# A change to a kernel

A Trainium2 kernel in raw Bass. Each change is traced through the code before it is run; then its result is given, and at the end why.

## The inputs

From the reference program:

~~~python
kernel_name = 'mk_xattn_ffn_d1_seqx_r8_a23d23'
~~~

The reference program's inputs, by name, type and shape:

~~~text
x: float32 [32, 64, 128]
ctx_1024: float32 [32, 64, 128]
fside_BxSx3_0: float32 [32, 64, 3]
L0_xattn_Wq: float32 [128, 128]
L0_xattn_bq: float32 [128]
L0_xattn_Wk: float32 [128, 128]
L0_xattn_bk: float32 [128]
L0_xattn_Wv: float32 [128, 128]
L0_xattn_bv: float32 [128]
L0_xattn_Wo: float32 [128, 128]
L0_xattn_bo: float32 [128]
L0_xattn_dist_emb: float32 [33, 16]
L0_ffn_gate_wi: float32 [128, 512]
L0_ffn_gate_bi: float32 [512]
L0_ffn_gate_wo: float32 [512, 128]
L0_ffn_gate_bo: float32 [128]
L0_ffn_exp_wi: float32 [8, 128, 512]
L0_ffn_exp_bi: float32 [8, 512]
L0_ffn_exp_wo: float32 [8, 512, 128]
L0_ffn_exp_bo: float32 [8, 128]
~~~

## The kernel

This version passes the check below. Parts that the changes do not touch are left out, as marked.

~~~python
from contextlib import ExitStack
import numpy as np
import concourse.bass as bass
from concourse import mybir
F32 = mybir.dt.float32
BF16 = mybir.dt.bfloat16
I32 = mybir.dt.int32
U32 = mybir.dt.uint32
ALU = mybir.AluOpType
ACT = mybir.ActivationFunctionType
AX = mybir.AxisListType
P = 128
SELU_ALPHA = 1.6732632423543772
SELU_SCALE = 1.0507009873554805
EPS = 1e-5
TWO_ONES = float(np.array([0x3F803F80], np.uint32).view(np.float32)[0])
MAX_DIST = 5.0
CAND = 32
CAP = 128
PRODUCTS = [(0, 0), (0, 1), (0, 2), (1, 0), (1, 1), (2, 0)]
def build(nc, x, ctx_in, pos, Wq, bq, Wk, bk, Wv, bv, Wo, bo, emb, g_wi, g_bi, g_wo, g_bo, e_wi, e_bi, e_wo, e_bo, out):
    B, L, D = x.shape
    BINS1, H = emb.shape
    NB = BINS1 - 1
    HD = D // H
    T = B * L // P
    F = g_wi.shape[1]
    FC = F // P
    E = e_wi.shape[0]
    NG = 4
    TG = T // NG
    GTOK = TG * P
    BG = GTOK // L
    JB = P // NB
    IB = L // JB
    HP = H // 2
    NPR = len(PRODUCTS)
    PR_ROWS = 2 * NPR * HD
    BR = 2 * 3
    KR = PR_ROWS + BR
    VW = 2 * HD + 2
    SC = HD ** -0.5
    SLOTS = E * CAP
    NC = T * CAND // P
    XWW = 3 * D + 4 * E
    MAXRI = T * CAND // CAP
    assert (L, D, NB, HD, P // CAND, CAP) == (64, P, 32, 8, TG, P)
    st = ExitStack()
    with st:
        def dram(name, shape, dt):
            return nc.dram_tensor(name, shape, dt, kind="Internal").ap()
        def sb(name, shape, dt, where=st):
            return where.enter_context(nc.sbuf_tensor(name, shape, dt))
        def sem(name):
            return st.enter_context(nc.semaphore(name))
        part_dram = {s: dram(f"part_dram_{s}", [P, NPR, B * L], BF16) for s in "qk"}
        bins_dram = dram("bins_dram", [T, JB, IB, 2, L], BF16)
        X = sb("X", [P, T, D], F32)
# ... lines 59 to 78 left out
        XW = sb("XW", [P, T, XWW], BF16)
# ... lines 80 to 87 left out
        CX = sb("CX", [P, T, D], F32, ab)
        XN = sb("XN", [P, 2, TG, D], F32, ab)
        XCT = sb("XCT", [P, 4, GTOK], F32, ab)
        XT, CT = XCT[:, 0:2, :], XCT[:, 2:4, :]
# ... lines 92 to 95 left out
        KS = sb("KS", [KR, 2, HP, 2, GTOK], BF16, ab)
        QS = sb("QS", [KR, 2, HP, GTOK], BF16, ab)
        rest = sb("rest", [P, GTOK], F32, ab)
        parts = {s: sb(f"parts_{s}", [P, 2, 3, GTOK], BF16, ab) for s in "qk"}
        VD = sb("VD", [P, B, HP, VW], F32, ab)
        BB = sb("BB", [P, 4, IB * P], BF16, ab)
        OH = sb("OH", [P, 2, IB * P], BF16, ab)
# ... lines 103 to 107 left out
        BD = sb("BD", [P, 3, H, JB], BF16, ab)
# ... lines 109 to 111 left out
        PR = CX[:, :, :].rearrange("p (a t) (h k) -> p a (t h) k", a=2, k=L)
        PT = XCT[:, :, :].rearrange("p (a b) (c n) -> p a (b c) n", a=2, n=P)
        mx = sb("mx", [P, 2, H], F32, ab)
        rsum = sb("rsum", [P, H], F32, ab)
        AO = sb("AO", [P, 2, D], F32, ab)
        AOT = sb("AOT", [P, 2, P], F32, ab)
# ... lines 118 to 127 left out
        GT1 = sb("GT1", [P, T, P], BF16)
        XC = sb("XC", [P, NC, XWW], BF16)
        OC = sb("OC", [P, NC, D], F32)
        OCr = sb("OCr", [P, NC, D], F32)
        OC3 = sb("OC3", [P, 3, NC, D], BF16)
        G2 = sb("G2", [P, NC, SLOTS], BF16)
        XN2T = sb("XN2T", [P, T * P], F32)
        SG = sb("SG", [P, 2, FC, GTOK], F32)
        GE = sb("GE", [P, 2, GTOK], F32)
        GR = sb("GR", [P, 2, GTOK], F32)
        LG = sb("LG", [P, TG, D], F32)
# ... lines 139 to 146 left out
        Wr = sb("Wr", [P, T, E], F32)
        Ub = sb("Ub", [P, T], BF16)
        rank = sb("rank", [P, T], F32)
        cnt = sb("cnt", [P, E + 2], F32)
        cnt_i = sb("cnt_i", [P, 2], I32)
        slot = sb("slot", [P, NC, E], F32)
        GT2 = sb("GT2", [P, NC, E, P], BF16)
        XG = sb("XG", [P, SLOTS], F32)
        he = sb("he", [P, 2, FC, CAP], F32)
        hr = sb("hr", [P, 2, FC, CAP], F32)
        SE = sb("SE", [P, E, FC, CAP], F32)
        eb_exp = sb("eb_exp", [P, E, FC], F32)
        eb_lin = sb("eb_lin", [P, E, FC], F32)
        memc = sb("memc", [P, NC, E], BF16)
        wsl = sb("wsl", [P, E], F32)
        Yr = sb("Yr", [P, 2, 2, D], F32)
        Y3 = sb("Y3", [P, 3, E, D], BF16)
        pair = [st.enter_context(nc.psum_tensor(f"pair{i}", [P, 1024], F32)) for i in range(4)]
        bank = [pair[i // 2][:, 512 * (i % 2):512 * (i % 2) + 512] for i in range(8)]
        SPS = [bank[0], bank[1], bank[2], bank[3]]
        PTP = [bank[4], bank[5]]
        OPS, MPS = bank[6], bank[7]
        YB = [OPS, MPS, PTP[1], OPS]
        NY = len(YB)
        LGB = [PTP[0], PTP[1], MPS, SPS[0]]
        d_pos, bins_done, d_binw, oh_done, q_parts, k_parts, s_mm, pool_c = map(sem, (
            "d_pos", "bins_done", "d_binw", "oh_done", "q_parts", "k_parts", "s_mm", "pool_c"))
        pool_const, d_out, var_done, rstd_done, d_small, xn_done, xb_done = map(sem, (
            "pool_const", "d_out", "var_done", "rstd_done", "d_small", "xn_done", "xb_done"))
        var2_done, rstd2_done, d_watt, d_tab, ct_tr, k_mm, v_mm, ct_ev = map(sem, (
            "var2_done", "rstd2_done", "d_watt", "d_tab", "ct_tr", "k_mm", "v_mm", "ct_ev"))
        k_hi, v_ev, xt_tr, q_mm, xt_ev, q_hi, bcol_ready, df_done = map(sem, (
            "k_hi", "v_ev", "xt_tr", "q_mm", "xt_ev", "q_hi", "bcol_ready", "df_done"))
        f_done, sq_done, d2_clamped, sqrt_done, near_done, edge_done, ge_done, d_gate = map(sem, (
            "f_done", "sq_done", "d2_clamped", "sqrt_done", "near_done", "edge_done", "ge_done", "d_gate"))
        d_ew, ao_tr, wo_mm, aot_ev, sub_done, exp_done, pv_mm, p_tr = map(sem, (
            "d_ew", "ao_tr", "wo_mm", "aot_ev", "sub_done", "exp_done", "pv_mm", "p_tr"))
        pt_ev, n2_tr, n2_ev, consts2, h_mm, sg_done, cnt_done, xc_mm = map(sem, (
            "pt_ev", "n2_tr", "n2_ev", "consts2", "h_mm", "sg_done", "cnt_done", "xc_mm"))
        xc_ev, g1_tr, xg_mm, xg_ev, g2_tr, gt2_ev, eh_mm = map(sem, (
            "xc_ev", "g1_tr", "xg_mm", "xg_ev", "g2_tr", "gt2_ev", "eh_mm"))
        se_done, he_done, dve_c, bd_zero, wq_scaled, k_r, q_r, bd_ready = map(sem, (
            "se_done", "he_done", "dve_c", "bd_zero", "wq_scaled", "k_r", "q_r", "bd_ready"))
        x2_done, mv2_done, n2_done, ao_done, lg_mm, lg_ev, rank_mm, cnt_half = map(sem, (
            "x2_done", "mv2_done", "n2_done", "ao_done", "lg_mm", "lg_ev", "rank_mm", "cnt_half"))
        dve_outer, g1_done, slot_mm, dve_inner, g2_done, ws_mm = map(sem, (
            "dve_outer", "g1_done", "slot_mm", "dve_inner", "g2_done", "ws_mm"))
        wsl_done, hr_done, y_mm, yb_done, y3_done, sc_mm, oc3_done = map(sem, (
            "wsl_done", "hr_done", "y_mm", "yb_done", "y3_done", "sc_mm", "oc3_done"))
        shift_done, p0_done, p1_done, p2_done, x2r_done, eb_mm, eb_row = map(sem, (
            "shift_done", "p0_done", "p1_done", "p2_done", "x2r_done", "eb_mm", "eb_row"))
        mem_mm, mem_ev, y0_done, yr_done, gt1_ev, eo_scaled, g1_zero, vs_done, w3_done = map(sem, (
            "mem_mm", "mem_ev", "y0_done", "yr_done", "gt1_ev", "eo_scaled", "g1_zero", "vs_done", "w3_done"))
        gb_mm, gb_ready, back_mm, d_watt2, d_bo, base_ready, base_rows = map(sem, (
            "gb_mm", "gb_ready", "back_mm", "d_watt2", "d_bo", "base_ready", "base_rows"))
        rsum_done, stats_done, vd_zero = map(sem, ("rsum_done", "stats_done", "vd_zero"))
        d_cx = [sem(f"d_cx{g}") for g in range(NG)]
        d_x = [sem(f"d_x{g}") for g in range(NG)]
        x_back = [sem(f"x_back{q}") for q in range(NC)]
        d_bb = [sem(f"d_bb{i}") for i in range(4)]
        d_part = {s: [sem(f"d_{s}part{i}") for i in range(2)] for s in "qk"}
        d_stack = {s: [sem(f"d_{s}stack{i}") for i in range(2)] for s in "qk"}
        STORES = 3
        STACKS = {"k": 2, "q": 1}
        def chain(eng, s, first=0):
            n = [0]
            def link(ins):
                n[0] += 1
                ins.then_inc(s, 1)
                eng.wait_ge(s, first + n[0])
            return link, n
        xt_dram = x.rearrange("b l d -> (b l) d").rearrange("(t p) d -> p t d", p=P)
        cx_dram = ctx_in.rearrange("b l d -> (b l) d").rearrange("(t p) d -> p t d", p=P)
# ... lines 220 to 222 left out
        tiles = lambda g: slice(TG * g, TG * (g + 1))
        block = st.enter_context(nc.Block())
        @block.sync
        def _(sp):
# ... lines 227 to 231 left out
            for g in range(NG):
                sp.dma_start(X[:, tiles(g), :], xt_dram[:, tiles(g), :]).then_inc(d_x[g], 16)
            def store_bins():
                sp.wait_ge(bins_done, 1)
                for b2 in range(2):
                    sp.dma_start(bins_dram[:, :, :, b2, :].rearrange("t j i m -> (j i) t m"), binv[b2 * L:(b2 + 1) * L, :, :]).then_inc(d_binw, 16)
            def spread_bins(t):
                if t == 0:
                    sp.wait_ge(d_binw, 32)
                if t >= 4:
                    sp.wait_ge(oh_done, t - 3)
                sp.dma_start(BB[:, t % 4, :], bins_dram[t].rearrange("j i b m -> j (i b m)").unsqueeze(1).broadcast_to([JB, NB, IB * P])
                             ).then_inc(d_bb[t % 4], 16)
            def store_parts(s, g):
                sp.wait_ge({"q": q_parts, "k": k_parts}[s], g + 1)
                now = slice(GTOK * g, GTOK * (g + 1))
                dst, src = part_dram[s][:, :, now], parts[s][:, g % 2]
                for first, last in ((0, 3), (3, 5), (5, 6)):
                    if s == "k":
                        take = src[:, 0:last - first, :]
                    else:
                        i = PRODUCTS[first][0]
                        take = src[:, i:i + 1, :].broadcast_to([P, last - first, GTOK])
                    sp.dma_start(dst[:, first:last, :], take).then_inc(d_part[s][g % 2], 16)
# ... lines 256 to 282 left out
            for t in range(4, T):
# ... lines 284 to 290 left out
                if t == TG + 2:
                    sp.dma_start(w_gi[:, :], g_wi).then_inc(d_gate, 16)
                    sp.dma_start(w_go[:, :, :], g_wo.rearrange("(c p) h -> p c h", p=P)).then_inc(d_gate, 16)
                    sp.dma_start(gbi[:, :], g_bi.rearrange("(c p) -> p c", p=P), allow_slow_non_contiguous=True).then_inc(d_gate, 16)
                    sp.dma_start(gbo_b[:, :], row(g_bo).broadcast_to([P, D])).then_inc(d_gate, 16)
                if t >= T - E:
                    e = t - (T - E)
                    sp.dma_start(w_ei[:, e, :], e_wi[e]).then_inc(d_ew, 16)
                    sp.dma_start(w_eo[:, e, :, :], e_wo[e].rearrange("(c p) h -> p c h", p=P)).then_inc(d_ew, 16)
            sp.dma_start(ebi[:, :, :], e_bi.rearrange("e (c p) -> p e c", p=P), allow_slow_non_contiguous=True).then_inc(d_ew, 16)
            sp.dma_start(ebo_rows[1:2, :, :], e_bo.rearrange("(a e) h -> a e h", a=1)).then_inc(d_ew, 16)
            sp.wait_ge(cnt_done, 1)
            outer = sp.value_load(cnt_i[0:1, 0:1], min_val=1, max_val=P // CAND)
            for g in range(NG):
                sp.wait_ge(x_back[g], outer)
                sp.dma_start(out_dram[:, tiles(g), :], X[:, tiles(g), :]).then_inc(d_out, 16)
            sp.wait_ge(d_out, 16 * NG)
        @block.gpsimd
        def _(pool):
# ... lines 310 to 342 left out
            pool.wait_ge(xn_done, NG)
            nc.gpsimd.tensor_tensor(X[:, :, :], X[:, :, :], bo_b[:, :].unsqueeze(1).broadcast_to([P, T, D]), ALU.add).then_inc(xb_done, 1)
            pool.wait_ge(xb_done, 1)
            for g in range(NG):
                pool.wait_ge(var2_done, g + 1)
                nc.gpsimd.tensor_tensor(rstd[:, tiles(g)], vare[:, tiles(g)], half_neg[:, tiles(g)], ALU.pow).then_inc(rstd2_done, 1)
            pool.wait_ge(mv2_done, T)
            nc.gpsimd.memset(G1[:, :, :].rearrange("p t n -> p (t n)").bitcast(F32), 0.0).then_inc(g1_zero, 1)
# ... lines 351 to 360 left out
            link(nc.gpsimd.tensor_copy(w3[1], Wr[:, :, :]))
            nc.gpsimd.tensor_tensor(w3[2], Wr[:, :, :], w3[1], ALU.subtract).then_inc(w3_done, 1)
        @block.scalar
        def _(act):
# ... lines 365 to 367 left out
            for g in range(NG):
                act.dma_start(CX[:, tiles(g), :], cx_dram[:, tiles(g), :]).then_inc(d_cx[g], 16)
                if g == 0:
                    for i, w in ((1, Wk), (2, Wv)):
# ... lines 372 to 377 left out
            def base_values(a, c):
                nc.scalar.activation(QS[PR_ROWS:KR, a, c:c + 2, :], base_m[:, c:c + 2].unsqueeze(2).broadcast_to([BR, 2, GTOK]),
                                     ACT.Copy).then_inc(base_rows, 1)
            def evac_ct(g):
                act.wait_ge(ct_tr, g + 1)
                if g >= 2:
                    act.wait_ge(k_mm, g - 1)
                    act.wait_ge(v_mm, g - 1)
                nc.scalar.activation(CT[:, g % 2, :].rearrange("p (b i j) -> p b i j", b=BG, j=JB),
                                     PTP[g % 2][:, :].rearrange("p (b j i) -> p b i j", b=BG, j=JB), ACT.Copy).then_inc(ct_ev, 1)
            def k_first(g):
                act.wait_ge(k_mm, g + 1)
                if g >= 2:
                    act.wait_ge(d_part["k"][g % 2], 16 * STORES * (g // 2))
                nc.scalar.activation(parts["k"][:, g % 2, 0, :], bank[g][:, :], ACT.Identity, bias=bcols[:, 1:2]).then_inc(k_hi, 1)
            def values(g):
                act.wait_ge(v_mm, g + 1)
                for h2 in range(2):
                    q = slice(h2 * L, (h2 + 1) * L)
                    nc.scalar.activation(VD[q, BG * g:BG * (g + 1), :, h2 * HD:(h2 + 1) * HD],
                                         (OPS, MPS)[g % 2][q, :].rearrange("p (b c d) -> p b c d", b=BG, c=HP), ACT.Copy).then_inc(v_ev, 1)
            def layer_norm(src, dst, g, done):
                for t in range(TG * g, TG * g + TG):
                    last = nc.scalar.activation(dst(t), src[:, t, :], ACT.Identity, scale=rstd[:, t:t + 1], bias=shift[:, t:t + 1])
                last.then_inc(done, 1)
            def ln_group(g):
                act.wait_ge(d_x[g], 16)
                act.wait_ge(shift_done, 1)
                if g >= 2:
                    act.wait_ge(xt_tr, g - 1)
                layer_norm(X, lambda t: XN[:, g % 2, t % TG, :], g, xn_done)
            def norm2(g):
                act.wait_ge(shift_done, g + 2)
                layer_norm(X, lambda t: XN2[:, t, :], g, n2_done)
            def evac_xt(g):
                act.wait_ge(xt_tr, g + 1)
                if g >= 2:
                    act.wait_ge(q_mm, g - 1)
                nc.scalar.activation(XT[:, g % 2, :], PTP[g % 2][:, :], ACT.Copy).then_inc(xt_ev, 1)
            def q_first(g):
                act.wait_ge(q_mm, g + 1)
                if g >= 2:
                    act.wait_ge(d_part["q"][g % 2], 16 * STORES * (g // 2))
                nc.scalar.activation(parts["q"][:, g % 2, 0, :], bank[g][:, :], ACT.Identity, bias=bcols[:, 3:4]).then_inc(q_hi, 1)
            evac_ct(0)
            evac_ct(1)
# ... lines 424 to 456 left out
            def aot(t):
                act.wait_ge(ao_tr, t + 1)
                if t >= 2:
                    act.wait_ge(wo_mm, t - 1)
                nc.scalar.activation(AOT[:, t % 2, :], MPS[:, 0:P], ACT.Identity, bias=bcols[:, 2:3]).then_inc(aot_ev, 1)
            def first_part(g):
                act.wait_ge(n2_done, g + 1)
                nc.scalar.activation(XW[:, tiles(g), 0:D], XN2[:, tiles(g), :], ACT.Copy).then_inc(p0_done, 1)
            def second_part(g):
                act.wait_ge(x2r_done, g + 1)
                nc.scalar.activation(XW[:, tiles(g), D:2 * D], x2r[:, :, :], ACT.Copy).then_inc(p1_done, 1)
            def evac_n2(g):
                act.wait_ge(n2_tr, g + 1)
                if g == 0:
                    act.wait_ge(s_mm, T)
                nc.scalar.activation(XN2T[:, GTOK * g:GTOK * (g + 1)], PTP[g % 2][:, :], ACT.Copy).then_inc(n2_ev, 1)
            for t in range(T):
                act.wait_ge(sub_done, t + 1)
# ... lines 475 to 514 left out
            for i in range(2):
                act.wait_ge(eb_mm, i + 1)
                nc.scalar.activation(ebo_rows[0:1, 4 * i:4 * i + 4, :].rearrange("a e h -> a (e h)"), SPS[2 + i][0:1, :], ACT.Copy).then_inc(eb_row, 1)
            act.wait_ge(consts2, 2)
            act.wait_ge(cnt_done, 1)
            outer = act.value_load(cnt_i[0:1, 0:1], min_val=1, max_val=P // CAND)
            inner = act.value_load(cnt_i[0:1, 1:2], min_val=1, max_val=MAXRI)
            with act.Fori(0, outer) as ro:
                for q in range(NC):
                    act.wait_ge(xc_mm, ro * NC + q + 1)
                    nc.scalar.activation(XC[:, q, :], bank[q][:, 0:XWW], ACT.Copy).then_inc(xc_ev, 1)
                for half in range(2):
                    act.wait_ge(g1_tr, ro * 2 + half + 1)
                    nc.scalar.activation(GT1[:, half * (T // 2):(half + 1) * (T // 2), :].rearrange("p t n -> p (t n)"),
                                         PTP[half][:, :].bitcast(BF16), ACT.Copy).then_inc(gt1_ev, 1)
                with act.Fori(ro * inner, ro * inner + inner) as k:
                    for i in range(2):
                        act.wait_ge(xg_mm, k * 2 + i + 1)
                        nc.scalar.activation(XG[:, i * 512:(i + 1) * 512], (OPS, MPS)[i][:, :], ACT.Copy).then_inc(xg_ev, 1)
                    def weigh(i):
                        if i == 0:
                            act.wait_ge(wsl_done, k + 1)
                        act.wait_ge(y_mm, k * NY + i + 1)
                        for j in range(2):
                            e = 2 * i + j
                            last = nc.scalar.activation(Y3[:, 0, e, :], YB[i][:, j * D:(j + 1) * D], ACT.Identity, scale=wsl[:, e:e + 1])
                        last.then_inc(y0_done, 1)
# ... lines 542 to 555 left out
        def _(dve):
# ... lines 557 to 559 left out
            dve.wait_ge(d_pos, 48)
            nc.vector.tensor_tensor(df, posq[:, :, :].unsqueeze(2).broadcast_to([P, T, L, 3]), posk, ALU.subtract).then_inc(df_done, 1)
            for g in range(NG):
                dve.wait_ge(d_x[g], 16)
# ... lines 564 to 571 left out
            link(last)
            nc.vector.tensor_scalar(vare[:, :], mv[:, :, 1], EPS, None, ALU.add).then_inc(var_done, 1)
            dve.wait_ge(d_watt2, 32)
            nc.vector.tensor_scalar(w_q[:, :], w_att[:, 0, :], SC, None, ALU.mult).then_inc(wq_scaled, 1)
# ... lines 576 to 579 left out
            def split(s, g, first_step=False):
                hi, bias, done_r = ((k_hi, bcols[:, 1:2], k_r), (q_hi, bcols[:, 3:4], q_r))[s == "q"]
                dve.wait_ge(hi, g + 1)
                p3 = parts[s][:, g % 2]
                nc.vector.scalar_tensor_tensor(out=rest[:, :], in0=bank[g][:, :], scalar=bias, in1=p3[:, 0, :],
                                               op0=ALU.add, op1=ALU.subtract).then_inc(done_r, 1)
                if first_step:
                    return
                split_end(s, g)
            def split_end(s, g):
                done_r, done = ((k_r, k_parts), (q_r, q_parts))[s == "q"]
                p3 = parts[s][:, g % 2]
                dve.wait_ge(done_r, g + 1)
                link(nc.vector.tensor_copy(p3[:, 1, :], rest[:, :]))
                nc.vector.tensor_tensor(p3[:, 2, :], rest[:, :], p3[:, 1, :], ALU.subtract).then_inc(done, 1)
                dve.wait_ge(done, g + 1)
            def shifts(ts):
                return nc.vector.scalar_tensor_tensor(out=shift[:, ts], in0=mv[:, ts, 0], scalar=-1.0, in1=rstd[:, ts], op0=ALU.mult, op1=ALU.mult)
            dve.wait_ge(rstd_done, 1)
            shifts(slice(0, T)).then_inc(shift_done, 1)
            dve.wait_ge(shift_done, 1)
            split("k", 0)
            dve.wait_ge(sqrt_done, 1)
            link(nc.vector.tensor_scalar(dv, dv, NB / MAX_DIST, float(NB), ALU.mult, ALU.min))
            nc.vector.tensor_scalar(rt, dv, 2.0 ** 23, -2.0 ** 23, ALU.add, ALU.add).then_inc(near_done, 1)
            dve.wait_ge(d_tab, 48)
            link(nc.vector.tensor_tensor(tab[:, :], tab[:, :], tab_last[:, :], ALU.subtract))
# ... lines 607 to 615 left out
            link(nc.vector.tensor_tensor(dv, sm, d2, ALU.is_gt))
            nc.vector.tensor_tensor(binv[:, :, :], rt, dv, ALU.subtract).then_inc(bins_done, 1)
            split("q", 0)
            split("k", 1)
# ... lines 620 to 634 left out
            def one_hot(t):
                dve.wait_ge(d_bb[t % 4], 16 * (t // 4 + 1))
                if t >= 2:
                    dve.wait_ge(s_mm, t - 1)
                nc.vector.tensor_scalar(OH[:, t % 2, :], BB[:, t % 4, :], bin_id[:, 0:1], None, ALU.is_equal).then_inc(oh_done, 1)
            def shifts2(g):
                dve.wait_ge(rstd2_done, g + 1)
                shifts(tiles(g)).then_inc(shift_done, 1)
            def parts2(g):
                dve.wait_ge(p0_done, g + 1)
                nc.vector.tensor_tensor(x2r[:, :, :], XN2[:, tiles(g), :], XW[:, tiles(g), 0:D], ALU.subtract).then_inc(x2r_done, 1)
            def parts2_end(g):
                dve.wait_ge(x2r_done, g + 1)
                dve.wait_ge(p1_done, g + 1)
                nc.vector.tensor_tensor(XW[:, tiles(g), 2 * D:3 * D], x2r[:, :, :], XW[:, tiles(g), D:2 * D], ALU.subtract).then_inc(p2_done, 1)
                dve.wait_ge(p2_done, g + 1)
            def after_attention(r, t):
                if r is not None:
                    dve.wait_ge(wo_mm, r + 1)
                    nc.vector.tensor_tensor(X[:, r, :], X[:, r, :], MPS[:, P:2 * P], ALU.add).then_inc(x2_done, 1)
                if t is not None:
                    dve.wait_ge(pv_mm, t + 1)
# ... lines 657 to 669 left out
                if r is not None:
                    dve.wait_ge(stats_done, r + 1)
                    nc.vector.bn_aggr(mv[:, r, :], stats[:, r, :]).then_inc(mv2_done, 1)
                    if r % TG == TG - 1:
                        dve.wait_ge(mv2_done, r + 1)
                        g = r // TG
                        nc.vector.tensor_scalar(vare[:, tiles(g)], mv[:, tiles(g), 1], EPS, None, ALU.add).then_inc(var2_done, 1)
            dve.wait_ge(pool_const, 4)
            split("q", 1)
# ... lines 679 to 684 left out
            for t in range(T):
# ... lines 686 to 692 left out
                nc.vector.tensor_tensor(PR[:, t % 2].rearrange("p h (i k) -> p h i k", i=2), rows,
                                        mx[:, t % 2].unsqueeze(2).unsqueeze(3).broadcast_to([P, H, 2, L // 2]), ALU.subtract).then_inc(sub_done, 1)
                if t + 2 < T:
                    one_hot(t + 2)
# ... lines 697 to 706 left out
                if t == 9:
                    dve.wait_ge(d_gate, 64)
                    nc.vector.tensor_scalar(w_go[:, :, :], w_go[:, :, :], SELU_SCALE, None, ALU.mult)
                    nc.vector.tensor_scalar(gb_exp[:, :], gbi[:, :], float(np.log(SELU_ALPHA)), None, ALU.add).then_inc(consts2, 1)
            after_attention(None, T - 1)
            after_attention(T - 2, None)
            dve.wait_ge(pool_const, 5)
            def gate_logits(g, us, n, o):
                dve.wait_ge(lg_mm, n)
                nc.vector.tensor_tensor(LG[:, us, :], o[:, :].rearrange("p (t h) -> p t h", t=TG)[:, us, :],
                                        gbo_b[:, :].unsqueeze(1).broadcast_to([P, us.stop - us.start, D]), ALU.add).then_inc(lg_ev, 1)
                dve.wait_ge(lg_ev, n)
            def maxima(g, us):
                for u in range(us.start, us.stop):
                    last = nc.vector.max(v8[:, TG * g + u, :], LG[:, u, :])
                link(last)
            def places_of_maxima(g, us):
                for u in range(us.start, us.stop):
                    last = nc.vector.max_index(i8[:, TG * g + u, :], v8[:, TG * g + u, :], LG[:, u, :])
                return last
            every = slice(0, TG)
            def choose():
                ts = slice(0, T)
                e_ = lambda a: a[:, :].unsqueeze(1).broadcast_to([P, T, E])
                link(nc.vector.tensor_copy(i2f[:, ts, :], i8[:, ts, 0:2]))
                for k_ in range(2):
                    last = nc.vector.tensor_tensor(eq[:, k_, ts], i2f[:, ts, k_:k_ + 1].broadcast_to([P, T, E]), e_(exp_iota), ALU.is_equal)
                link(last)
                link(nc.vector.tensor_tensor(XW[:, ts, 3 * D + 3 * E:], eq[:, 0, ts], eq[:, 1, ts], ALU.add))
                nc.vector.reduce_max(Ub[:, ts], XW[:, ts, 3 * D + 3 * E:], AX.X).then_inc(f_done, 1)
                link(nc.vector.tensor_tensor(vs[:, ts], v8[:, ts, 0], v8[:, ts, 1], ALU.add))
                nc.vector.reciprocal(vs[:, ts], vs[:, ts]).then_inc(vs_done, 1)
            for g in range(NG):
                for c in range(FC):
# ... lines 741 to 744 left out
                    nc.vector.scalar_tensor_tensor(out=SG[:, g % 2, c, :], in0=GE[:, n % 2, :], scalar=SELU_ALPHA,
                                                   in1=GR[:, n % 2, :], op0=ALU.min, op1=ALU.add).then_inc(sg_done, 1)
                    if n == 1:
                        after_attention(T - 1, None)
# ... lines 749 to 754 left out
                if g == 0:
                    dve.wait_ge(gb_mm, 1)
                    nc.vector.tensor_tensor(gbo_b[:, :], gbo_b[:, :], OPS[:, 0:D], ALU.add).then_inc(gb_ready, 1)
                    dve.wait_ge(gb_ready, 1)
                    shifts2(NG - 1)
                    parts2(NG - 2)
                    dve.wait_ge(d_ew, 16 * (2 * E + 2))
                    nc.vector.tensor_scalar(eb_lin[:, :, :], ebi[:, :, :], -SELU_ALPHA, None, ALU.add)
                    nc.vector.tensor_scalar(eb_exp[:, :, :], ebi[:, :, :], float(np.log(SELU_ALPHA)), None, ALU.add).then_inc(consts2, 1)
                    dve.wait_ge(consts2, 2)
                if g >= 1:
# ... lines 766 to 772 left out
                one = slice(u, u + 1)
                gate_logits(NG - 1, one, NG + u, LGB[u])
                maxima(NG - 1, one)
                last = places_of_maxima(NG - 1, one)
            link(last)
            choose()
            ts = slice(0, T)
            FAR = 4.0 * B * L
            link(nc.vector.tensor_scalar(rank[:, :], Ub[:, :], -FAR, FAR, ALU.mult, ALU.add))
            dve.wait_ge(rank_mm, 1)
            link(nc.vector.tensor_tensor(rank[:, :], rank[:, :], MPS[:, T * E:T * E + T], ALU.add))
            nc.vector.reduce_max(cnt[:, 0:1], MPS[:, T * E + T:T * E + 2 * T], AX.X)
            link(nc.vector.reduce_sum(cnt[:, 2:], MPS[:, 0:T * E].rearrange("p (t e) -> p e t", e=E), AX.X))
            link(nc.vector.reduce_max(cnt[:, 1:2], cnt[:, 2:], AX.X))
            nc.vector.tensor_scalar(cnt[:, 0:1], cnt[:, 0:1], float(CAND - 1), float(CAND), ALU.add, ALU.max)
            link(nc.vector.tensor_scalar(cnt[:, 1:2], cnt[:, 1:2], float(CAP - 1), float(CAP), ALU.add, ALU.max))
            link(nc.vector.tensor_scalar(cnt[:, 1:2], cnt[:, 1:2], float(MAXRI * CAP), None, ALU.min))
            link(nc.vector.tensor_copy(cnt_i[:, :], cnt[:, 0:2]))
            nc.vector.tensor_scalar(cnt_i[:, 0:1], cnt_i[:, 0:1], CAND.bit_length() - 1, None, ALU.logical_shift_right).then_inc(cnt_half, 1)
            nc.vector.tensor_scalar(cnt_i[:, 1:2], cnt_i[:, 1:2], CAP.bit_length() - 1, None, ALU.logical_shift_right).then_inc(cnt_done, 1)
            dve.wait_ge(cnt_half, 1)
            dve.wait_ge(cnt_done, 1)
            outer = dve.value_load(cnt_i[0:1, 0:1], min_val=1, max_val=P // CAND)
            inner = dve.value_load(cnt_i[0:1, 1:2], min_val=1, max_val=MAXRI)
            OSTEPS, ISTEPS = 10, 2
            dve.wait_ge(g1_zero, 1)
            with dve.Fori(0, outer) as ro:
                olink, on = chain(dve, dve_outer, ro * OSTEPS)
                for j in range(TG):
                    last = nc.vector.tensor_tensor(G1[:, j::TG, j * CAND:(j + 1) * CAND],
                                                   rank[:, j::TG].unsqueeze(2).broadcast_to([P, NC, CAND]),
                                                   slot_iota[:, 0:CAND].unsqueeze(1).broadcast_to([P, NC, CAND]), ALU.is_equal)
                last.then_inc(g1_done, 1)
                dve.wait_ge(g1_done, ro + 1)
                olink(nc.vector.tensor_scalar(rank[:, :], rank[:, :], -float(CAND), None, ALU.add))
                olink(nc.vector.memset(OC[:, :, :], 0.0))
                dve.wait_ge(mem_mm, ro + 1)
                nc.vector.tensor_copy(memc[:, :, :], OPS[:, 0:NC * E].rearrange("p (q e) -> p q e", e=E)).then_inc(mem_ev, 1)
                dve.wait_ge(mem_ev, ro + 1)
                olink(nc.vector.tensor_scalar(slot[:, :, :], memc[:, :, :], -FAR, FAR, ALU.mult, ALU.add))
                dve.wait_ge(slot_mm, ro + 1)
                olink(nc.vector.tensor_tensor(slot[:, :, :], slot[:, :, :], MPS[:, 0:NC * E].rearrange("p (q e) -> p q e", e=E), ALU.add))
                with dve.Fori(ro * inner, ro * inner + inner) as k:
                    ilink, inn = chain(dve, dve_inner, k * ISTEPS)
                    for q in range(NC):
                        last = nc.vector.tensor_tensor(G2[:, q, :].rearrange("p (e s) -> p e s", e=E),
                                                       slot[:, q, :].unsqueeze(2).broadcast_to([P, E, CAP]),
                                                       slot_iota[:, :].unsqueeze(1).broadcast_to([P, E, CAP]), ALU.is_equal)
                        last.then_inc(g2_done, 1)
                    dve.wait_ge(g2_done, k * NC + NC)
                    ilink(nc.vector.tensor_scalar(slot[:, :, :], slot[:, :, :], -float(CAP), None, ALU.add))
                    def evac_gt2(q):
                        dve.wait_ge(g2_tr, k * NC + q + 1)
                        nc.vector.tensor_copy(GT2[:, q].rearrange("p e n -> p (e n)"), PTP[q % 2][:, :].bitcast(BF16)).then_inc(gt2_ev, 1)
                    def selu(e):
                        dve.wait_ge(he_done, k * E + e + 1)
                        for c in range(FC // 2, FC):
                            last = nc.vector.tensor_scalar(hr[:, e % 2, c, :], bank[e % 4][:, c * CAP:(c + 1) * CAP],
                                                           eb_lin[:, e, c:c + 1], -SELU_ALPHA, ALU.add, ALU.max)
                        last.then_inc(hr_done, 1)
                        dve.wait_ge(hr_done, k * E + e + 1)
                        nc.vector.scalar_tensor_tensor(out=SE[:, e], in0=he[:, e % 2], scalar=SELU_ALPHA, in1=hr[:, e % 2],
                                                       op0=ALU.min, op1=ALU.add).then_inc(se_done, 1)
                    def weigh_rest(i):
                        dve.wait_ge(y0_done, k * NY + i + 1)
                        for j in range(2):
                            e = 2 * i + j
                            last = nc.vector.scalar_tensor_tensor(out=Yr[:, i % 2, j], in0=YB[i][:, j * D:(j + 1) * D], scalar=wsl[:, e:e + 1],
                                                                  in1=Y3[:, 0, e, :], op0=ALU.mult, op1=ALU.subtract)
                        last.then_inc(yr_done, 1)
                        dve.wait_ge(yr_done, k * NY + i + 1)
                        es = slice(2 * i, 2 * i + 2)
                        nc.vector.tensor_copy(Y3[:, 1, es], Yr[:, i % 2]).then_inc(yb_done, 1)
                        dve.wait_ge(yb_done, k * NY + i + 1)
                        nc.vector.tensor_tensor(Y3[:, 2, es], Yr[:, i % 2], Y3[:, 1, es], ALU.subtract).then_inc(y3_done, 1)
                    evac_gt2(0)
                    evac_gt2(1)
                    dve.wait_ge(ws_mm, k + 1)
                    nc.vector.reduce_sum(wsl[:, :], OPS[:, 0:3 * E].rearrange("p (e s) -> p e s", s=3), AX.X).then_inc(wsl_done, 1)
                    dve.wait_ge(wsl_done, k + 1)
                    evac_gt2(2)
                    selu(0)
                    evac_gt2(3)
                    for e in range(1, E):
                        selu(e)
                        if e % 2 == 1 and e >= 3:
                            weigh_rest((e - 3) // 2)
                    weigh_rest(NY - 1)
                    dve.wait_ge(sc_mm, k + 1)
                    ilink(nc.vector.tensor_tensor(OC[:, :, :], OC[:, :, :], bank[4][:, :].rearrange("p (q h) -> p q h", q=NC), ALU.add))
                    assert inn[0] == ISTEPS, inn
                for i in range(2):
                    qs = slice(2 * i, 2 * i + 2)
                    olink(nc.vector.tensor_copy(OC3[:, 0, qs], OC[:, qs, :]))
                    olink(nc.vector.tensor_tensor(OCr[:, qs, :], OC[:, qs, :], OC3[:, 0, qs], ALU.subtract))
                    olink(nc.vector.tensor_copy(OC3[:, 1, qs], OCr[:, qs, :]))
                    nc.vector.tensor_tensor(OC3[:, 2, qs], OCr[:, qs, :], OC3[:, 1, qs], ALU.subtract).then_inc(oc3_done, 1)
                for q in range(NC):
                    dve.wait_ge(back_mm, ro * NC + q + 1)
                    nc.vector.tensor_tensor(X[:, tiles(q), :], X[:, tiles(q), :], bank[q][:, :].rearrange("p (t h) -> p t h", t=TG), ALU.add).then_inc(x_back[q], 1)
                for q in range(NC):
                    dve.wait_ge(x_back[q], ro + 1)
                assert on[0] == OSTEPS, on
        @block.tensor
        def _(pe):
            mm, tr = nc.tensor.matmul, nc.tensor.transpose
            def ctx_transposes(g):
                pe.wait_ge(d_cx[g], 16)
                if g >= 2:
                    pe.wait_ge(ct_ev, g - 1)
                for u in range(TG):
                    last = tr(PTP[g % 2][:, u * P:(u + 1) * P], CX[:, TG * g + u, :], ident[:, :])
                last.then_inc(ct_tr, 1)
            def project_kv(g):
                pe.wait_ge(ct_ev, g + 1)
                mm(bank[g][:, :], w_att[:, 1, :], CT[:, g % 2, :], start=True, stop=True).then_inc(k_mm, 1)
                if g >= 2:
                    pe.wait_ge(v_ev, 2 * (g - 1))
                wv = w_att[:, 2, :].rearrange("p (c h d) -> p h c d", h=2, d=HD)
                for b in range(BG):
                    for h2 in range(2):
                        last = mm((OPS, MPS)[g % 2][h2 * L:(h2 + 1) * L, b * L:(b + 1) * L],
                                  CT[:, g % 2, b * L:(b + 1) * L], wv[:, h2], start=True, stop=True)
                last.then_inc(v_mm, 1)
# ... lines 897 to 904 left out
            def x_transposes(g):
                pe.wait_ge(xn_done, g + 1)
                if g >= 2:
                    pe.wait_ge(xt_ev, g - 1)
                else:
                    pe.wait_ge(ct_ev, NG)
                for u in range(TG):
                    last = tr(PTP[g % 2][:, u * P:(u + 1) * P], XN[:, g % 2, u, :], ident[:, :])
                last.then_inc(xt_tr, 1)
            def project_q(g):
                pe.wait_ge(xt_ev, g + 1)
                pe.wait_ge(k_r, g + 1)
                mm(bank[g][:, :], w_q[:, :], XT[:, g % 2, :], start=True, stop=True).then_inc(q_mm, 1)
            pe.wait_ge(wq_scaled, 1)
            for g in range(2):
# ... lines 920 to 951 left out
            def p_transposes(t):
                pe.wait_ge(exp_done, t + 1)
                for half in range(2):
                    if t >= 1:
                        pe.wait_ge(pt_ev, 2 * (t - 1) + half + 1)
                    else:
                        pe.wait_ge(xt_ev, NG)
                    for c in range(4):
                        cc = 4 * half + c
                        last = tr(PTP[half][:, c * P:(c + 1) * P], PR[:, t % 2, 2 * cc:2 * cc + 2, :].rearrange("p h k -> p (h k)"), ident[:, :])
                    last.then_inc(p_tr, 1)
            def p_v(t):
                if t >= 1:
                    pe.wait_ge(ao_done, t)
                else:
                    pe.wait_ge(v_ev, 2 * NG)
                for c in range(HP):
                    if c % 4 == 0:
                        pe.wait_ge(pt_ev, 2 * t + c // 4 + 1)
                    for b2 in range(2):
                        last = mm(OPS[b2 * L:(b2 + 1) * L, c * VW:(c + 1) * VW], PT[:, t % 2, c, b2 * L:(b2 + 1) * L],
                                  VD[:, 2 * t + b2, c, :], start=True, stop=True)
                last.then_inc(pv_mm, 1)
            def ao_transpose(t):
                pe.wait_ge(ao_done, t + 1)
                if t >= 1:
                    pe.wait_ge(x2_done, t)
                tr(MPS[:, 0:P], AO[:, t % 2, :], ident[:, :]).then_inc(ao_tr, 1)
            def out_project(t):
                pe.wait_ge(aot_ev, t + 1)
                mm(MPS[:, P:2 * P], AOT[:, t % 2, :], w_att[:, 3, :], start=True, stop=True).then_inc(wo_mm, 1)
            x_transposes(2)
            biases(0)
# ... lines 985 to 990 left out
            def n2_transposes(g):
                pe.wait_ge(n2_done, g + 1)
                if g >= 2:
                    pe.wait_ge(n2_ev, g - 1)
                else:
                    pe.wait_ge(pt_ev, 2 * (T - 1 + g) - 1 + g)
                for u in range(TG):
                    last = tr(PTP[g % 2][:, u * P:(u + 1) * P], XN2[:, TG * g + u, :], ident[:, :])
                last.then_inc(n2_tr, 1)
            def hidden(g, c):
                n = FC * g + c
                if n == 0:
                    pe.wait_ge(d_gate, 64)
                if n in (0, 2):
                    pe.wait_ge(sub_done, T - 1 + n // 2)
                if c == 0:
                    pe.wait_ge(n2_ev, g + 1)
                if n >= 4:
                    pe.wait_ge(sg_done, n - 3)
                mm(SPS[n % 4][:, :], w_gi[:, c * P:(c + 1) * P], XN2T[:, GTOK * g:GTOK * (g + 1)], start=True, stop=True).then_inc(h_mm, 1)
            for t in range(T):
                if t == T - 1:
# ... lines 1013 to 1028 left out
            def gate_correction():
                for c in range(FC):
                    last = mm(OPS[:, 0:D], neg_alpha[:, :], w_go[:, c, :], start=(c == 0), stop=(c == FC - 1))
                last.then_inc(gb_mm, 1)
            def expert_corrections():
                for i in range(2):
                    pe.wait_ge(eo_scaled, i + 1)
                    for c in range(FC // 2):
                        last = mm(SPS[2 + i][0:1, :], neg_alpha[:, 0:1], w_eo[:, 4 * i:4 * i + 4, c, :], start=(c == 0), stop=(c == FC // 2 - 1))
                    last.then_inc(eb_mm, 1)
# ... lines 1039 to 1070 left out
            mm(MPS[:, T * E:T * E + T], lower[:, :], Ub[:, :], start=True, stop=True)
            mm(MPS[:, T * E + T:T * E + 2 * T], ones_bf[:, :], Ub[:, :], start=True, stop=True).then_inc(rank_mm, 1)
            expert_corrections()
            pe.wait_ge(cnt_done, 1)
# ... lines 1075 to 1078 left out
            with pe.Fori(0, outer) as ro:
                pe.wait_ge(g1_done, ro + 1)
                for q in range(NC):
                    for j in range(TG):
                        last = mm(OPS[:, q * E:(q + 1) * E], G1[:, TG * q + j, :], XW[:, TG * q + j, 3 * D + 3 * E:], start=(j == 0), stop=(j == TG - 1))
                last.then_inc(mem_mm, 1)
                def places():
                    pe.wait_ge(mem_ev, ro + 1)
                    for q in range(NC - 1):
                        mm(MPS[:, (q + 1) * E:NC * E].rearrange("p (q e) -> p q e", e=E), ones_bf[:, :],
                           memc[:, q:q + 1, :].broadcast_to([P, NC - 1 - q, E]), start=(q == 0), stop=False, skip_group_check=True)
                    mm(MPS[:, 0:NC * E].rearrange("p (q e) -> p q e", e=E), lower[:, :], memc[:, :, :], start=False, stop=True,
                       skip_group_check=True).then_inc(slot_mm, 1)
                def g1_transposes(half):
                    pb = PTP[half][:, :].bitcast(BF16)
                    for u in range(T // 2):
                        last = tr(pb[:, u * P:(u + 1) * P], G1[:, half * (T // 2) + u, :], ident_bf[:, :])
                    last.then_inc(g1_tr, 1)
# ... lines 1097 to 1104 left out
                with pe.Fori(ro * inner, ro * inner + inner) as k:
                    for q in range(NC):
                        pe.wait_ge(g2_done, k * NC + q + 1)
                        pe.wait_ge(xc_ev, ro * NC + q + 1)
                        for s in range(3):
                            for i in range(2):
# ... lines 1111 to 1114 left out
                    def g2_transposes(q):
                        if q >= 2:
                            pe.wait_ge(gt2_ev, k * NC + q - 1)
                        pb = PTP[q % 2][:, :].bitcast(BF16)
                        for e in range(E):
                            last = tr(pb[:, e * P:(e + 1) * P], G2[:, q, e * CAP:(e + 1) * CAP], ident_bf[:, :])
                        last.then_inc(g2_tr, 1)
                    def hidden(e):
                        if e >= 4:
                            pe.wait_ge(se_done, k * E + e - 3)
                        b = bank[e % 4]
                        for c in range(FC):
                            last = mm(b[:, c * CAP:(c + 1) * CAP], w_ei[:, e, c * P:(c + 1) * P], XG[:, e * CAP:(e + 1) * CAP],
                                      start=True, stop=True)
                        last.then_inc(eh_mm, 1)
                    def output(e):
                        i, j = e // 2, e % 2
                        pe.wait_ge(se_done, k * E + e + 1)
                        if e == 0:
                            pe.wait_ge(wsl_done, k + 1)
                        if e == 4:
                            pe.wait_ge(gt2_ev, k * NC + NC)
                        if e == E - 2:
                            pe.wait_ge(yr_done, k * NY + 1)
                        o = YB[i][:, j * D:(j + 1) * D]
                        mm(o, ones_row[:, :], ebo_rows[:, e, :], start=True, stop=False)
                        for c in range(FC):
                            last = mm(o, SE[:, e, c, :], w_eo[:, e, c, :], start=False, stop=(c == FC - 1))
                        if j == 1:
                            last.then_inc(y_mm, 1)
                    def scatter(i):
                        pe.wait_ge(y3_done, k * NY + i + 1)
                        for q in range(NC):
                            for e in range(2 * i, 2 * i + 2):
                                for s in range(3):
                                    last = mm(PTP[0][:, q * D:(q + 1) * D], GT2[:, q, e, :], Y3[:, s, e, :],
                                              start=(i == 0 and q == 0 and e == 0 and s == 0), stop=(e == E - 1 and s == 2), skip_group_check=True)
                        return last
                    pe.wait_ge(gt1_ev, ro * 2 + 2)
                    g2_transposes(0)
                    g2_transposes(1)
                    pe.wait_ge(xg_ev, k * 2 + 2)
                    hidden(0)
                    for e in range(E):
                        for q in range(NC):
                            last = mm(OPS[:, 3 * e:3 * e + 3], G2[:, q, e * CAP:(e + 1) * CAP],
                                      XC[:, q, 3 * D + e:3 * D + 3 * E:E], start=(q == 0), stop=(q == NC - 1))
                    last.then_inc(ws_mm, 1)
                    g2_transposes(2)
                    hidden(1)
                    g2_transposes(3)
                    for e in range(2, E + 2):
                        if e < E:
                            hidden(e)
                        output(e - 2)
                        if e == E - 1:
                            scatter(0)
                    for i in range(1, NY):
                        last = scatter(i)
                    last.then_inc(sc_mm, 1)
                for q in range(NC):
                    if q % 2 == 0:
                        pe.wait_ge(oc3_done, ro * 2 + q // 2 + 1)
                    for j in range(TG):
                        for s in range(3):
                            last = mm(bank[q][:, j * D:(j + 1) * D], GT1[:, TG * q + j, :], OC3[:, s, q, :], start=(s == 0), stop=(s == 2))
                    last.then_inc(back_mm, 1)
_INS = ['x', 'ctx_1024', 'fside_BxSx3_0', 'L0_xattn_Wq', 'L0_xattn_bq', 'L0_xattn_Wk', 'L0_xattn_bk', 'L0_xattn_Wv',
        'L0_xattn_bv', 'L0_xattn_Wo', 'L0_xattn_bo', 'L0_xattn_dist_emb', 'L0_ffn_gate_wi', 'L0_ffn_gate_bi',
        'L0_ffn_gate_wo', 'L0_ffn_gate_bo', 'L0_ffn_exp_wi', 'L0_ffn_exp_bi', 'L0_ffn_exp_wo', 'L0_ffn_exp_bo']
def kernel(**inputs):
    import numpy as _np
    import concourse.bacc as _bacc
    from concourse import mybir as _mybir
    from concourse.bass_utils import run_bass_kernel_spmd as _run
    nc = _bacc.Bacc("TRN2", target_bir_lowering=False, num_devices=1)
    arrays, args = {}, []
    for name in _INS:
        a = _np.ascontiguousarray(inputs[name])
        arrays[f"in_{name}_dram"] = a
        args.append(nc.dram_tensor(f"in_{name}_dram", a.shape, _mybir.dt.from_np(a.dtype), kind="ExternalInput").ap())
    out = nc.dram_tensor("out_dram", inputs['x'].shape, _mybir.dt.float32, kind="ExternalOutput").ap()
    build(nc, *args, out)
    r = _run(nc, [arrays], core_ids=[0])
    return r.results[0]["out_dram"]
~~~

## The check

Each version is built for the chip and then run in the instruction-level simulator with its race detector on. The run must end, and the outputs must be finite and agree with the reference within bounds. A version can fail by a data race, a semaphore race, a deadlock, NaN or inf, wrong values, a read of memory that it has not written, or a refusal by the build. The simulator fills memory that was never written with NaN and refuses most reads of bytes that still belong to an earlier tile. The race detector takes semaphore waits and drains, with what follows from them, as order. Queue order serves between TensorE's matmuls and transposes, except in the row-tile case below; on another engine it does not order a compute instruction's write after an earlier compute instruction's read, whatever the distance. It also counts as data races, when nothing orders them, two engines on one PSUM bank and 32-partition quadrant, reads included; two matmuls from different row tiles of one tiling mode into one bank and quadrant; and two Pool instructions in which different Q7 cores both read or both write the same 16 partitions, the cores being counted from each operand's start partition. A wait on an engine's compute instruction covers its earlier compute instructions. Most reads of SBUF or PSUM bytes last written under another tensor's name are refused, padding included.

## Change 1, to the kernel above

~~~diff
--- before.py
+++ after.py
@@ -168,6 +168,8 @@
         OPS, MPS = bank[6], bank[7]
         YB = [OPS, MPS, PTP[1], OPS]
         NY = len(YB)
+        SCB = [PTP[0], SPS[0]]
+        BKB = [SPS[1], SPS[2], SPS[3], SPS[0]]
         LGB = [PTP[0], PTP[1], MPS, SPS[0]]
         d_pos, bins_done, d_binw, oh_done, q_parts, k_parts, s_mm, pool_c = map(sem, (
             "d_pos", "bins_done", "d_binw", "oh_done", "q_parts", "k_parts", "s_mm", "pool_c"))
@@ -191,8 +193,9 @@
             "x2_done", "mv2_done", "n2_done", "ao_done", "lg_mm", "lg_ev", "rank_mm", "cnt_half"))
         dve_outer, g1_done, slot_mm, dve_inner, g2_done, ws_mm = map(sem, (
             "dve_outer", "g1_done", "slot_mm", "dve_inner", "g2_done", "ws_mm"))
-        wsl_done, hr_done, y_mm, yb_done, y3_done, sc_mm, oc3_done = map(sem, (
-            "wsl_done", "hr_done", "y_mm", "yb_done", "y3_done", "sc_mm", "oc3_done"))
+        wsl_done, hr_done, y_mm, yb_done, y3_done, sc_mm = map(sem, (
+            "wsl_done", "hr_done", "y_mm", "yb_done", "y3_done", "sc_mm"))
+        oc3_done = [sem(f"oc3_done{half}") for half in range(2)]
         shift_done, p0_done, p1_done, p2_done, x2r_done, eb_mm, eb_row = map(sem, (
             "shift_done", "p0_done", "p1_done", "p2_done", "x2r_done", "eb_mm", "eb_row"))
         mem_mm, mem_ev, y0_done, yr_done, gt1_ev, eo_scaled, g1_zero, vs_done, w3_done = map(sem, (
@@ -794,7 +797,7 @@
             dve.wait_ge(cnt_done, 1)
             outer = dve.value_load(cnt_i[0:1, 0:1], min_val=1, max_val=P // CAND)
             inner = dve.value_load(cnt_i[0:1, 1:2], min_val=1, max_val=MAXRI)
-            OSTEPS, ISTEPS = 10, 2
+            OSTEPS, ISTEPS = 4, 9
             dve.wait_ge(g1_zero, 1)
             with dve.Fori(0, outer) as ro:
                 olink, on = chain(dve, dve_outer, ro * OSTEPS)
@@ -858,18 +861,18 @@
                         if e % 2 == 1 and e >= 3:
                             weigh_rest((e - 3) // 2)
                     weigh_rest(NY - 1)
-                    dve.wait_ge(sc_mm, k + 1)
-                    ilink(nc.vector.tensor_tensor(OC[:, :, :], OC[:, :, :], bank[4][:, :].rearrange("p (q h) -> p q h", q=NC), ALU.add))
+                    for half in range(2):
+                        qs = slice(2 * half, 2 * half + 2)
+                        dve.wait_ge(sc_mm, k * 2 + half + 1)
+                        ilink(nc.vector.tensor_tensor(OC[:, qs, :], OC[:, qs, :], SCB[half][:, :].rearrange("p (q h) -> p q h", q=NC)[:, qs, :], ALU.add))
+                        ilink(nc.vector.tensor_copy(OC3[:, 0, qs], OC[:, qs, :]))
+                        ilink(nc.vector.tensor_tensor(OCr[:, qs, :], OC[:, qs, :], OC3[:, 0, qs], ALU.subtract))
+                        ilink(nc.vector.tensor_copy(OC3[:, 1, qs], OCr[:, qs, :]))
+                        nc.vector.tensor_tensor(OC3[:, 2, qs], OCr[:, qs, :], OC3[:, 1, qs], ALU.subtract).then_inc(oc3_done[half], 1)
                     assert inn[0] == ISTEPS, inn
-                for i in range(2):
-                    qs = slice(2 * i, 2 * i + 2)
-                    olink(nc.vector.tensor_copy(OC3[:, 0, qs], OC[:, qs, :]))
-                    olink(nc.vector.tensor_tensor(OCr[:, qs, :], OC[:, qs, :], OC3[:, 0, qs], ALU.subtract))
-                    olink(nc.vector.tensor_copy(OC3[:, 1, qs], OCr[:, qs, :]))
-                    nc.vector.tensor_tensor(OC3[:, 2, qs], OCr[:, qs, :], OC3[:, 1, qs], ALU.subtract).then_inc(oc3_done, 1)
                 for q in range(NC):
                     dve.wait_ge(back_mm, ro * NC + q + 1)
-                    nc.vector.tensor_tensor(X[:, tiles(q), :], X[:, tiles(q), :], bank[q][:, :].rearrange("p (t h) -> p t h", t=TG), ALU.add).then_inc(x_back[q], 1)
+                    nc.vector.tensor_tensor(X[:, tiles(q), :], X[:, tiles(q), :], BKB[q][:, :].rearrange("p (t h) -> p t h", t=TG), ALU.add).then_inc(x_back[q], 1)
                 for q in range(NC):
                     dve.wait_ge(x_back[q], ro + 1)
                 assert on[0] == OSTEPS, on
@@ -1142,13 +1145,13 @@
                             last = mm(o, SE[:, e, c, :], w_eo[:, e, c, :], start=False, stop=(c == FC - 1))
                         if j == 1:
                             last.then_inc(y_mm, 1)
-                    def scatter(i):
+                    def scatter(i, half):
                         pe.wait_ge(y3_done, k * NY + i + 1)
-                        for q in range(NC):
+                        for q in range(2 * half, 2 * half + 2):
                             for e in range(2 * i, 2 * i + 2):
                                 for s in range(3):
-                                    last = mm(PTP[0][:, q * D:(q + 1) * D], GT2[:, q, e, :], Y3[:, s, e, :],
-                                              start=(i == 0 and q == 0 and e == 0 and s == 0), stop=(e == E - 1 and s == 2), skip_group_check=True)
+                                    last = mm(SCB[half][:, q * D:(q + 1) * D], GT2[:, q, e, :], Y3[:, s, e, :],
+                                              start=(i == 0 and q == 2 * half and e == 0 and s == 0), stop=(e == E - 1 and s == 2), skip_group_check=True)
                         return last
                     pe.wait_ge(gt1_ev, ro * 2 + 2)
                     g2_transposes(0)
@@ -1168,16 +1171,19 @@
                             hidden(e)
                         output(e - 2)
                         if e == E - 1:
-                            scatter(0)
-                    for i in range(1, NY):
-                        last = scatter(i)
-                    last.then_inc(sc_mm, 1)
+                            scatter(0, 0)
+                            scatter(0, 1)
+                    for half in range(2):
+                        for i in range(1, NY - 1):
+                            scatter(i, half)
+                    for half in range(2):
+                        scatter(NY - 1, half).then_inc(sc_mm, 1)
                 for q in range(NC):
                     if q % 2 == 0:
-                        pe.wait_ge(oc3_done, ro * 2 + q // 2 + 1)
+                        pe.wait_ge(oc3_done[q // 2], ro * inner + inner)
                     for j in range(TG):
                         for s in range(3):
-                            last = mm(bank[q][:, j * D:(j + 1) * D], GT1[:, TG * q + j, :], OC3[:, s, q, :], start=(s == 0), stop=(s == 2))
+                            last = mm(BKB[q][:, j * D:(j + 1) * D], GT1[:, TG * q + j, :], OC3[:, s, q, :], start=(s == 0), stop=(s == 2))
                     last.then_inc(back_mm, 1)
 _INS = ['x', 'ctx_1024', 'fside_BxSx3_0', 'L0_xattn_Wq', 'L0_xattn_bq', 'L0_xattn_Wk', 'L0_xattn_bk', 'L0_xattn_Wv',
         'L0_xattn_bv', 'L0_xattn_Wo', 'L0_xattn_bo', 'L0_xattn_dist_emb', 'L0_ffn_gate_wi', 'L0_ffn_gate_bi',
~~~

### Trace

1. Hunks in order.
 - Names: `SCB = [PTP[0], SPS[0]]` (banks 4, 0) and `BKB` (banks 1, 2, 3, 0).
 - Semaphores: `oc3_done` becomes a list of two.
 - DVE constants: `OSTEPS, ISTEPS` go from 10, 2 to 4, 9.
 - DVE body: the `OC` add is cut into two halves, reading `SCB[half]` after `sc_mm` values `k * 2 + half + 1`; the `OC3`/`OCr` split moves into the k loop; the `X` add reads `BKB[q]`.
 - PE `scatter(i, half)`: two q per call, bank `SCB[half]`, new start condition.
 - PE call order: `scatter(0, 0)`, `scatter(0, 1)` at e = 7, then i = 1, 2 for each half, then i = 3 for each half with an increment.
 - PE back matmuls: wait on `oc3_done[q // 2]` for `ro * inner + inner`, writing `BKB[q]`.

2. Constants. T = 16 (TG = 4, NG = 4), NC = 16 * 32 / 128 = 4, E = 8 by the use of `4 * i + 4` and NY = 4. The `olink` calls left are `rank`, `memset(OC)`, `slot` scale and `slot` add: 4. The `ilink` calls are the `slot` decrement plus 4 per half: 9. Both asserts hold, and `chain(dve, dve_inner, k * ISTEPS)` stays continuous: k = 0 reaches 9, k = 1 begins at 9. Counting the printed names gives 141 semaphores before and 142 after, below the 256 on the core, of which some are reserved.

3. Count on `sc_mm`. `scatter(NY - 1, half).then_inc(sc_mm, 1)` runs twice per k. k = 0: values 1, 2, waited as 1, 2. k = 1: 3, 4. With inner = 3, the first trip of ro = 1 has k = 3 and waits 7, 8, which is 6 earlier increments plus 1 and 2. `scatter` returns its last matmul, and matmuls complete in program order, so value 1 covers all writes into bank 4 for the trip.

4. Count on `oc3_done[h]`. DVE adds 1 per k to each. At the end of outer trip ro, (ro + 1) * inner have been made, and PE waits `ro * inner + inner`. For ro = 0, inner = 2 that is 2: the k = 0 increment alone cannot satisfy it. DVE cannot run ahead into the next ro, since it waits on `back_mm`. The same expression is already a `Fori` bound on PE, so both registers exist there. inner has `min_val=1`, so at least one trip writes `OC3`.

5. Does `scatter(0, 1)` meet a reader of bank 0? Bank 0 carries `hidden(0)` and `hidden(4)`. At e = 7 the issue order is `hidden(7)` (bank 3), `output(5)`, `scatter(0, 0)`, `scatter(0, 1)`. `output(4)` at e = 6 waited `se_done` >= k*8 + 5, and that increment follows `dve.wait_ge(hr_done, k * E + e + 1)` for e = 4, so the DVE read is over. The ACT producer of `he` is left out, but `selu` waits `he_done`, the same event that lets `hidden(4)` replace `hidden(0)`'s result.

6. Does anything write bank 0 or 4 between the first and last scatter? After e = 7 come `output(6)` and `output(7)`, both into `YB[3]`, which is OPS (bank 6). `YB[2]` is bank 5. The transposes into bank 4 ended with `g2_transposes(2)`, and `output(4)` waited `gt2_ev` >= k*4 + 4, so DVE had read bank 4. No writer intrudes.

7. Written bits. Half 0 sets start only at i = 0, q = 0, e = 0, s = 0; half 1 only at q = 2. By the Trainium skill's PSUM page, first_mm clears the bits of the whole bank, so q = 1 and q = 3, without start, overwrite on first touch and add later. In bank 0 this also drops the bits left by `hidden(4)`. Later calls i = 1, 2, 3 never set start. DVE reads cols 0 to 255 of bank 4 and 256 to 511 of bank 0, exactly those written.

8. Could DVE read one bank while PE writes it? Half 0 is read from bank 4 while PE runs `scatter(3, 1)` into bank 0: different banks. Half 1 is read after value 2. PE then either waits for the next trip's `g2_done` before its `XG` matmuls, hence before `hidden(0)` and `g2_transposes(0)`, and DVE issues those `G2` ops after the `ilink` waits of the half 1 add; or it goes to the back matmuls.

9. Back matmuls. q = 0 goes to bank 1, q = 1 to bank 2, once `oc3_done[0]` is met; DVE may then still be reading bank 0. Banks 1, 2, 3 were last read for e = 5, 6, 7, whose `se_done` values 6, 7, 8 were waited in `output`. q = 3 writes bank 0 after q = 2's wait on `oc3_done[1]`, which follows the linked read of bank 0. The map avoids the overlap.

10. Reads of `BKB[q]` against the next ro. DVE waits every `x_back[q]` to `ro + 1` before the next `G1`, and PE opens with `pe.wait_ge(g1_done, ro + 1)`. So the next `XC` matmuls into banks 0 to 3 cannot overtake the reads. `back_mm` order and `X` tiles are unchanged, so the index q still matches.

11. Repeated writes of `OC3` and `OCr` across k. The last op of each half is not linked: it reads `OCr` and `OC3[:, 1]`. For half 0, half 1's `ilink` waits follow on the same engine and cover it. For half 1, `dve.wait_ge(g2_done, k * NC + NC)` of the next trip waits on later DVE instructions, which covers it before `OCr` is rewritten. Across ro, PE's reads of `OC3` are closed by DVE's `back_mm` waits, and the `memset` of `OC` follows them too.

12. Is the repeated split numerically the same? `OC` accumulates over k; each trip re-splits the running sum, and PE reads only after the last trip's increment. The intermediate splits are discarded.

13. Could the waits form a cycle? DVE at half 0 needs `scatter(3, 0)`, which needs `y3_done` 4 from `weigh_rest(3)`, issued earlier on DVE. `weigh_rest(3)` needs `y0_done` from ACT, which needs `y_mm` 4 from `output(7)`, issued before those scatters. The per-half loop for i = 1, 2 only asks for earlier `y3_done` values. No cycle. `Y3` is rewritten by ACT in trip k + 1 only after `y_mm` of that trip, later on PE than these scatters.

14. Operand check: the half add has one PSUM input with fp32 output in SBUF; each matmul stays inside one bank. Lines 542-555, 1097-1104 and 1111-1114 are left out; nothing printed shows `oc3_done` used there.

15. Weighing: no printed place leaves an access unordered or a count off. The riskiest new access is half 1's scatter into bank 0 beside `hidden(4)` and the next `hidden(0)`; it is closed by `pe.wait_ge(se_done, k * E + e + 1)` on one side and by `g2_done` after the linked add on the other. A pass is the forecast; the remaining risk would be a bank conflict through an unseen line.

Verdict before the run: it passes the check (chance of passing: 90 in 100).

### Result

The version passed the check.

## Why change 1 passed

A near version failed with a data race:

~~~text
PsumBankConflict: PSUM bank conflict (core 0): PE WRITE(pair0) and the earlier DVE READ(pair0) both use PSUM bank 0, partitions 0-31, and nothing orders them: the earlier instruction is DVE instruction #380 and engine PE is only synchronized with DVE instructions through #379.
Prior Instruction I-1683 : DVE TensorTensor wait:S[sc_mm]>=R[DVE_tmp_1680] out=[dt.float32@OC_set+256:[[512, 128], [1, 256]]] in=[dt.float32@OC_set+256:[[512, 128], [1, 256]], dt.float32@pair0_set+256:[[1024, 128], [1, 256]]] op=AluOpType.add  update:S[dve_inner]++1
[cut]
~~~

From that version to this one:

~~~diff
--- before.py
+++ after.py
@@ -170,4 +170,5 @@
         NY = len(YB)
         SCB = [PTP[0], SPS[0]]
+        BKB = [SPS[1], SPS[2], SPS[3], SPS[0]]
         LGB = [PTP[0], PTP[1], MPS, SPS[0]]
         d_pos, bins_done, d_binw, oh_done, q_parts, k_parts, s_mm, pool_c = map(sem, (
@@ -872,5 +873,5 @@
                 for q in range(NC):
                     dve.wait_ge(back_mm, ro * NC + q + 1)
-                    nc.vector.tensor_tensor(X[:, tiles(q), :], X[:, tiles(q), :], bank[q][:, :].rearrange("p (t h) -> p t h", t=TG), ALU.add).then_inc(x_back[q], 1)
+                    nc.vector.tensor_tensor(X[:, tiles(q), :], X[:, tiles(q), :], BKB[q][:, :].rearrange("p (t h) -> p t h", t=TG), ALU.add).then_inc(x_back[q], 1)
                 for q in range(NC):
                     dve.wait_ge(x_back[q], ro + 1)
@@ -1183,5 +1184,5 @@
                     for j in range(TG):
                         for s in range(3):
-                            last = mm(bank[q][:, j * D:(j + 1) * D], GT1[:, TG * q + j, :], OC3[:, s, q, :], start=(s == 0), stop=(s == 2))
+                            last = mm(BKB[q][:, j * D:(j + 1) * D], GT1[:, TG * q + j, :], OC3[:, s, q, :], start=(s == 0), stop=(s == 2))
                     last.then_inc(back_mm, 1)
 _INS = ['x', 'ctx_1024', 'fside_BxSx3_0', 'L0_xattn_Wq', 'L0_xattn_bq', 'L0_xattn_Wk', 'L0_xattn_bk', 'L0_xattn_Wv',
~~~

The weak point is bank 0. `SCB = [PTP[0], SPS[0]]` puts the second scatter half there, and DVE reads it in the half 1 add. Meanwhile PE may start the back matmuls as soon as `oc3_done[0]` reaches `ro * inner + inner`, which does not cover that add.

`BKB = [SPS[1], SPS[2], SPS[3], SPS[0]]` keeps this safe: q = 0 and q = 1 go to banks 1 and 2. Bank 0 is left to q = 3, after the `oc3_done[1]` wait made at q = 2. Half 1's last subtract signals that semaphore, behind the linked add.

The near version wrote `bank[q]`, so q = 0 hit bank 0. Its message shows this: PE WRITE of pair0 against the DVE add reading `pair0_set+256`, 256 wide, instruction #380, with PE synchronized only through #379. That #379 is likely half 0's last subtract, the `oc3_done[0]` signaller.

The kernel before the change used `bank[q]` safely: the scatter sum sat only in `bank[4]`, and the `OC3` split followed its linked add.

The rule, two engines on one bank and quadrant without order, is in the message, the stated check and the Trainium skill's PSUM page. There, different addresses in one bank still collide.

On a chip. No chip run of this version is shown, and a pass in the simulator leaves that open.

The trace in hindsight. The forecast was right. Step 9 decided it: banks 1 and 2 while DVE may still read bank 0, then bank 0 only behind `oc3_done[1]`. Step 5 is false where it calls `he_done` "the same event that lets `hidden(4)` replace `hidden(0)`'s result": `hidden(4)` waits `pe.wait_ge(se_done, k * E + e - 3)`, that is k*8 + 1. Its conclusion stands through `output(4)`'s wait for k*8 + 5. Recounts hold: 141 and 142 semaphores, 4 and 9 links, `sc_mm` 7 and 8 at k = 3. Step 5 leans on ACT's left-out `he` code and step 10 on the left-out `XC` matmuls; the pass shows no conflict there in the simulated run. Step 15 ranked the scatter riskiest, while the near version broke at the back matmuls of step 9.

To carry over. When one completion semaphore is split into halves so that a consumer starts earlier, check that the banks it writes first are not ones that the producer engine's later half still reads.
